# A change to a kernel

A Trainium2 kernel in raw Bass. Each change is traced through the code before it is run; then its result is given, and at the end why.

## The inputs

From the reference program:

~~~python
kernel_name = 'mk_prb_d1_jaxref_r4_01e920'
_drawn_inputs = setup_inputs
def setup_inputs(seed: int=0):
    np.random.seed(seed)
    _w = jnp.asarray
    def _L0_attn_setup():
        import jax, jax.numpy as jnp
        import numpy as np
        B, N, C = (2, 512, 256)
        H = 16
        D = C // H
        key = jax.random.key(seed)
        ks = jax.random.split(key, 5)
        s = 0.02
        return {'x': jax.random.normal(ks[0], (B, N, C), dtype=jnp.float32), 'qkv_w': jax.random.normal(ks[1], (C, 3 * C), dtype=jnp.float32) * s, 'qkv_b': jax.random.normal(ks[2], (3 * C,), dtype=jnp.float32) * s, 'proj_w': jax.random.normal(ks[3], (C, C), dtype=jnp.float32) * s, 'proj_b': jax.random.normal(ks[4], (C,), dtype=jnp.float32) * s}
    _L0_attn_in = _L0_attn_setup()
    def _L0_ffn_setup():
        import jax, jax.numpy as jnp
        import numpy as np
        DIM = 256
        HIDDEN = 768
        SCALE = 1.0 / 127.0
        def _dequant(w_int, dtype):
            return w_int.astype(dtype) * jnp.asarray(SCALE, dtype)
        key = jax.random.key(seed)
        k_x, k_g, k_u, k_d = jax.random.split(key, 4)
        x = jax.random.normal(k_x, (4, 512, DIM), dtype=jnp.float32)
        w_gate = jax.random.randint(k_g, (HIDDEN, DIM), -127, 128, dtype=jnp.int32)
        w_up = jax.random.randint(k_u, (HIDDEN, DIM), -127, 128, dtype=jnp.int32)
        w_down = jax.random.randint(k_d, (DIM, HIDDEN), -127, 128, dtype=jnp.int32)
        return {'x': x, 'w_gate': w_gate, 'w_up': w_up, 'w_down': w_down}
    _L0_ffn_in = _L0_ffn_setup()
    _d = {'L0_attn_x': _L0_attn_in['x'], 'L0_attn_qkv_w': _L0_attn_in['qkv_w'], 'L0_attn_qkv_b': _L0_attn_in['qkv_b'], 'L0_attn_proj_w': _L0_attn_in['proj_w'], 'L0_attn_proj_b': _L0_attn_in['proj_b'], 'L0_ffn_w_gate': _L0_ffn_in['w_gate'], 'L0_ffn_w_up': _L0_ffn_in['w_up'], 'L0_ffn_w_down': _L0_ffn_in['w_down']}
    _x0 = _d['L0_attn_x']
    _d['L0_attn_x'] = jax.random.normal(jax.random.fold_in(jax.random.key(seed), 1), (8, 512, 256), dtype=_x0.dtype)
    del _x0
    return _d
def setup_inputs(seed=0):
    import zlib
    import numpy as np
    out = dict(_drawn_inputs(seed))
    spreads = {}
    factors = {'L0_attn_qkv_w': 64.0,
     'L0_attn_qkv_b': 64.0,
     'L0_attn_proj_w': 64.0,
     'L0_attn_proj_b': 64.0}
    for name, (base, spread) in spreads.items():
        noise = np.random.default_rng([zlib.crc32(name.encode()), seed]).standard_normal(out[name].shape)
        drawn = base * np.exp(spread * noise) if base else spread * noise
        out[name] = jnp.asarray(drawn.astype(out[name].dtype))
    for name, factor in factors.items():
        out[name] = (out[name] * factor).astype(out[name].dtype)
    return out
~~~

## The kernel

This version passes the check below. Parts that the changes do not touch are left out, as marked.

~~~python
from contextlib import ExitStack
import concourse.bass as bass
from concourse import mybir
F32 = mybir.dt.float32
F32R = mybir.dt.float32r
I32 = mybir.dt.int32
ALU = mybir.AluOpType
ACT = mybir.ActivationFunctionType
AX_X = mybir.AxisListType.X
P = 128
ROWS = 8
TOK = 512
NT = TOK // P
C = 256
KC = C // P
HEADS = 16
HD = C // HEADS
HG = 4
NG = HEADS // HG
PAIRS = HEADS // 2
HID = 768
KH = HID // P
STEPS = NG * NT
LEAD = 6
SCALE = float(HD) ** -0.5
QUANT = 1.0 / 127.0
EPS = 1e-5
HALF = 64
STACK = 3 * HD
WITH_MAX = STACK + 2
DENSE_BANKS = 3
WARM_UP = 8
SPREADS = 2
STACK_LOADS = 8
MAX_DELAY = 1
HIGH_AT = (0, 1)
BUSY_AFTER = {"last": 4, ("o", 3): 4, ("ot", 1): 4}
STEADY = [
    (0, 2, "v", 0, 0),
    (1, 2, "v", 1, 0),
    (2, 0, "up", 4, 0), (2, 1, "max", 1, 0), (2, 2, "o", 3, -1), (2, 2, "gate", 5, 0),
    (3, 0, "ot", 1, -1), (3, 2, "up", 5, 0), (3, 2, "xn", 0, 1),
    (4, 0, "xn", 1, 1), (4, 2, "proj", 0, -1),
    (5, 0, "q", 0, 1), (5, 2, "proj", 1, -1),
    (6, 0, "k", 0, 1), (6, 1, "max", 2, 0), (6, 2, "q", 1, 1),
    (7, 0, "o", 0, 0), (7, 2, "k", 1, 1),
    (8, 2, "down", 0, 0),
    (9, 0, "o", 1, 0), (9, 2, "down", 1, 0),
    (10, 1, "max", 3, 0), (10, 2, "down", 2, 0),
    (11, 0, "gate", 0, 1), (11, 2, "down", 3, 0),
    (12, 0, "up", 0, 1), (12, 2, "gate", 1, 1),
    (13, 0, "up", 1, 1), (13, 2, "o", 2, 0), (13, 2, "gate", 2, 1),
    (14, 0, "up", 2, 1), (14, 1, "max", 0, 1), (14, 2, "gate", 3, 1),
    (15, 0, "up", 3, 1), (15, 2, "ot", 0, 0), (15, 2, "gate", 4, 1),
]
WPREP = ("wgate", "wup", "wdown")
FIRST = [
    (0, 0, "xn", 0, 1), (0, 0, "xn", 1, 1), (1, 0, "q", 0, 1), (1, 2, "k", 0, 1),
    (2, 0, "wgate", 0, 1), (2, 0, "wgate", 1, 1), (2, 0, "wgate", 2, 1),
    (3, 0, "wup", 0, 1), (3, 0, "wup", 1, 1), (3, 0, "wup", 2, 1),
    (4, 0, "wdown", 0, 1), (4, 0, "wdown", 1, 1), (4, 0, "wdown", 2, 1),
    (5, 0, "q", 1, 1), (6, 0, "k", 1, 1),
    (7, 0, "gate", 0, 1), (7, 2, "up", 0, 1),
    (10, 2, "gate", 1, 1), (11, 2, "up", 1, 1),
    (12, 2, "gate", 2, 1), (13, 2, "up", 2, 1), (13, 2, "max", 0, 1),
    (14, 2, "gate", 3, 1),
    (15, 0, "up", 3, 1), (15, 2, "gate", 4, 1),
]
ON_ACT = ("xn", "q", "k", "max", "ot", "gate") + WPREP
ALL = tuple({kind for _, _, kind, _, _ in STEADY + FIRST})
SQUARES_AFTER = ("gate", 1)
DECISION_AFTER = ("max", 0)
STATS_AT = ((8, 0), (8, 2), (9, 0), (9, 2))
AVERAGE_AT = (10, 0)
HIGH_DELAY = 2
SLOTS = 3
class Row:
    def __init__(self, at, like):
        self.at, self.like = at, like
    def has(self, offset):
        return 0 <= self.like + offset < ROWS
def chunks_of(like):
    if like < 0:
        return FIRST
    return [c for c in STEADY if 0 <= like + c[4] < ROWS]
def rows_of(engine, step):
    step(Row(-1, -1))
    step(Row(0, 0))
    with engine.Fori(1, ROWS - 2) as b:
        step(Row(b, 1))
    step(Row(ROWS - 2, ROWS - 2))
    step(Row(ROWS - 1, ROWS - 1))
    step(Row(ROWS, ROWS))
PER_ROW = {kind: sum(c[2] == kind for c in STEADY) for kind in ALL}
def count(row, kinds, chunk=None, kind=None, index=None):
    like = row.like
    mine = chunks_of(like)
    if chunk is None:
        (chunk,) = [c for c in mine if c[2] == kind and c[3] == index]
    total = sum(c[2] in kinds for r in range(-1, like) for c in chunks_of(r))
    total += sum(c[2] in kinds for c in mine[:mine.index(chunk) + 1])
    return total + sum(PER_ROW[kind] for kind in kinds) * (row.at - like)
OFFSET = {c[2:4]: c[4] for c in STEADY}
def of_data(row, offset, kind, index):
    back = offset - OFFSET[kind, index]
    return count(Row(row.at + back, row.like + back), ALL, kind=kind, index=index)
def build(nc, x, qkv_w, qkv_b, proj_w, proj_b, w_gate, w_up, w_down, out):
    x_rows = x.rearrange("b (t p) c -> b p t c", p=P)
    out_rows = out.rearrange("b (t p) c -> b p t c", p=P)
    q_spread = nc.dram_tensor("q_spread", [C, 2, TOK], F32, kind="Internal").ap()
    k_spread = nc.dram_tensor("k_spread", [C, 2, TOK], F32, kind="Internal").ap()
    with ExitStack() as ctx:
        def sb(name, shape, dt=F32):
            return ctx.enter_context(nc.sbuf_tensor(name, shape, dt))
        def ps(name, shape):
            return ctx.enter_context(nc.psum_tensor(name, shape, F32))
        def sem(name):
            return ctx.enter_context(nc.semaphore(name))
        w_qkv = [sb(f"w_qkv{i}", [P, KC, 3 * C], F32R) for i in "hl"]
        w_g = [sb(f"w_g{i}", [P, KC, HID], F32R) for i in "hl"]
        w_u = [sb(f"w_u{i}", [P, KC, HID], F32R) for i in "hl"]
        w_d = [sb(f"w_d{i}", [P, KH, C], F32R) for i in "hl"]
        w_p = [sb(f"w_p{i}", [P, KC, C], F32R) for i in "hl"]
# ... lines 124 to 127 left out
        xn = sb("xn", [P, NT, C])
# ... lines 129 to 133 left out
        xn_t = [sb(f"xn_t{i}", [P, KC, TOK], F32R) for i in "hl"]
        qk_parts = [sb(f"qk_parts{i}", [P, 2, 2, TOK], F32R) for i in range(KC)]
        ot_parts = sb("ot_parts", [P, KC, 2, TOK], F32R)
# ... lines 137 to 149 left out
        hid_t = [sb(f"hid_t{i}", [P, KH, TOK], F32R) for i in "hl"]
# ... lines 151 to 176 left out
        w_low = sem("w_low")
        w_float = sem("w_float")
        squares_done = sem("squares_done")
        squares_sum = sem("squares_sum")
        exact_known = sem("exact_known")
        st_done = sem("st_done")
        exp_done = sem("exp_done")
        s_done = sem("s_done")
        max_done = sem("max_done")
        pv_done = sem("pv_done")
        o_raw_done = sem("o_raw_done")
        inv_done = sem("inv_done")
        dense_done = sem("dense_done")
        act_done = sem("act_done")
        dense_free = sem("dense_free")
        hid_high = sem("hid_high")
        hid_low = sem("hid_low")
        stats_done = sem("stats_done")
        moments_done = sem("moments_done")
        var_done = sem("var_done")
        rstd_done = sem("rstd_done")
        xn_done = sem("xn_done")
        resid_ready = sem("resid_ready")
        block = ctx.enter_context(nc.Block())
        def bank_of(row, chunk):
            return dense[(count(Row(row.like, row.like), ALL, chunk) - 1) % DENSE_BANKS]
        def chunks_at(row, step, slot):
            return [c for c in chunks_of(row.like) if c[:2] == (step, slot)]
        def pair_ahead(row, step, half):
            s = step + LEAD
            if not 0 <= STEPS * row.like + s < STEPS * ROWS:
                return None
            n = 2 * (s % NT) + half
            return s % STEPS // NT, n // NT, n % NT, 2 * (STEPS * row.at + s) + half, s // STEPS
        def score_bank(row, half):
            return st_bank if row.like == -1 and half == 1 else s_bank
        def after_scores(row, step):
            return row.like == ROWS - 1 and step >= STEPS - LEAD
        def transposed_bank(row, step, half):
            return s_bank if after_scores(row, step) and half == 1 else st_bank
        def of_row(row, offset):
            return Row(row.at + offset, row.like + offset)
        def weight_place(kind, i):
            w = {"wgate": w_g, "wup": w_u, "wdown": w_d}[kind]
            if kind == "wdown":
                return w, (slice(None), slice(2 * i, 2 * i + 2), slice(None))
            return w, (slice(None), slice(None), slice(C * i, C * (i + 1)))
        @block.sync
        def _(sp):
            def load_x(at):
                sp.dma_start(xn[:, :, :], x_rows[at]).then_inc(x_in, 16)
            def raw_weight(n, dst, src):
                sp.dma_start(dst, src).then_inc(w_in[n], 16)
            def spread_heads(row, kind, i):
                to, which = (q_spread, 0) if kind == "q" else (k_spread, 1)
                sp.wait_ge(dense_free, count(row, ALL, kind=kind, index=i))
                sp.dma_start(to[P * i:P * (i + 1)], qk_parts[i][:, which, :, :].bitcast(F32)).then_inc(spread[i], 16)
            def heads_spread(row, i):
                sp.wait_ge(bias_in, 48)
                sp.wait_ge(spread[i], 16 * SPREADS * (row.at + 2))
# ... lines 237 to 249 left out
            def step(row):
                if row.like == -1:
                    for half in range(2):
                        tiles = slice(half * NT // 2, (half + 1) * NT // 2)
                        sp.dma_start(xn[:, tiles, :], x_rows[0, :, tiles]).then_inc(x0_in[half], 16)
                    raw_weight(0, raw_qkv, qkv_w.rearrange("(k p) n -> p k n", p=P))
                    sp.dma_start(qk_bias[:, :], qkv_b[0:2 * C].rearrange("(k p) -> p k", p=P),
                                 allow_slow_non_contiguous=True).then_inc(bias_in, 16)
                    raw_weight(2, raw_g.bitcast(I32).rearrange("p (k n) -> p k n", n=C),
                               w_gate.rearrange("(k p) n -> p k n", p=P))
# ... lines 260 to 266 left out
                if row.has(2):
                    sp.wait_ge(dense_done, count(row, ALL, kind="xn", index=1))
                    load_x(row.at + 2)
                if row.has(1):
                    spread_heads(row, "q", 0)
                if row.like == ROWS:
                    for half in range(2):
                        tiles = slice(half * NT // 2, (half + 1) * NT // 2)
                        sp.wait_ge(dense_free, count(row, ALL, kind="proj", index=half))
                        sp.dma_start(out_rows[row.at - 1, :, tiles], resid[:, tiles, :]).then_inc(out_done, 16)
                    sp.wait_ge(out_done, 16 * (row.at + 1))
                elif row.has(-1):
                    sp.wait_ge(dense_free, count(row, ALL, kind="proj", index=1))
                    sp.dma_start(out_rows[row.at - 1], resid[:, :, :]).then_inc(out_done, 16)
                if row.has(1):
# ... lines 282 to 297 left out
        def _(pool):
# ... lines 299 to 306 left out
            def deviation(number):
                pool.wait_ge(moments_done, NT * (number + 1))
                nc.gpsimd.tensor_tensor(rstd[:, :], moments[:, :, 1], eps[:, :], ALU.add).then_inc(var_done, 1)
                pool.wait_ge(var_done, number + 1)
                nc.gpsimd.tensor_tensor(rstd[:, :], rstd[:, :], minus_half[:, :], ALU.pow).then_inc(rstd_done, 1)
            def normalise(number):
                pool.wait_ge(const_pool, 1)
                pool.wait_ge(rstd_done, number + 1)
                for t in range(NT):
                    nc.gpsimd.tensor_scalar(xn[:, t, :], xn[:, t, :], moments[:, t, 0:1], rstd[:, t:t + 1],
                                            ALU.subtract, ALU.mult).then_inc(xn_done, 1)
            def hidden_low(row, chunk):
                n = count(row, ("up",), chunk)
                pool.wait_ge(dense_free, count(row, ALL, chunk))
                pool.wait_ge(hid_high, n)
                m = chunk[3]
                nc.gpsimd.tensor_tensor(hid_t[1][:, m, :], hid[:, m % 2, :], hid_t[0][:, m, :].bitcast(F32),
                                        ALU.subtract).then_inc(hid_low, 1)
            def step(row):
                if row.like == -1:
                    deviation(0)
                    pool.wait_ge(dense_done, count(row, ALL, kind="wup", index=2))
                    nc.gpsimd.memset(v_ones[:, :, :, :], 1.0).then_inc(v_ones_ready, 1)
                for s in range(STEPS):
# ... lines 331 to 345 left out
        def _(act):
            def split_high(n, dst, src):
                act.wait_ge(w_in[n], 16)
                nc.scalar.activation(dst, src, ACT.Copy).then_inc(w_high, 1)
            def exp(row, s, half):
                n = 2 * (STEPS * row.at + s) + half
                act.wait_ge(st_done, n + 1)
                if half == 0 and STEPS * row.like + s >= 2:
                    act.wait_ge(pv_done, STEPS * row.at + s - 1)
                if row.like == 0 and s < 2:
                    act.wait_ge(squares_done, 3)
                nc.scalar.activation(probs[:, s % 2, 2 * half:2 * half + 2, :], transposed_bank(row, s, half)[:, :, :],
                                     ACT.Exp, scale=SCALE).then_inc(exp_done, 1)
            def take(row, chunk):
                _, _, kind, i, offset = chunk
                bank = bank_of(row, chunk)
                act.wait_ge(dense_done, count(row, ALL, chunk))
                if kind == "xn":
                    nc.scalar.activation(xn_t[0][:, i, :], bank[:, :], ACT.Copy).then_inc(act_done, 1)
                elif kind in ("q", "k"):
                    which = 0 if kind == "q" else 1
# ... lines 367 to 370 left out
                    nc.scalar.activation(qk_parts[i][:, which, HIGH_AT[which], :], bank[:, :], ACT.Identity,
                                         bias=qk_bias[:, KC * which + i:KC * which + i + 1]).then_inc(act_done, 1)
                elif kind == "max":
                    if 4 * (row.like + offset) + i >= 1:
                        act.wait_ge(max_in[(i - 1) % NG], 32 * (row.at + (1 if i else 0) + offset))
                    nc.scalar.activation(max_t[0][:, :], bank[0:HG * NT, 0:P], ACT.Copy).then_inc(act_done, 1)
                elif kind == "ot":
                    nc.scalar.activation(ot_parts[:, i, 0, :], bank[:, :], ACT.Copy).then_inc(act_done, 1)
                elif kind == "gate":
                    if count(Row(row.like, row.like), ("gate",), chunk) > 2:
                        two_before = (offset, "up", i - 2) if i >= 2 else (offset - 1, "up", i + KH - 2)
                        act.wait_ge(dense_free, of_data(row, *two_before))
                    nc.scalar.activation(gated[:, i % 2, :], bank[:, :], ACT.Tanh, scale=0.5 * QUANT).then_inc(act_done, 1)
                else:
# ... lines 385 to 387 left out
            def square_lows():
                act.wait_ge(dense_free, count(Row(-1, -1), ALL, kind="wdown", index=2))
                act.wait_ge(w_low, 3)
                for n, w in enumerate((w_g, w_u, w_d)):
                    if n:
                        act.wait_ge(squares_done, n)
                    low = w[1][:, :, :].rearrange("p k n -> p (k n)").bitcast(F32)
                    nc.scalar.activation(raw[:, 0:KH * C], low, ACT.Square,
                                         accum_out=low_squares[:, n:n + 1]).then_inc(squares_done, 1)
            def hidden_high(row, chunk):
                act.wait_ge(dense_free, count(row, ALL, chunk))
                m = chunk[3]
                nc.scalar.activation(hid_t[0][:, m, :], hid[:, m % 2, :], ACT.Copy).then_inc(hid_high, 1)
            def hidden_highs(row, at):
                for r in (of_row(row, -1), row):
                    if -1 <= r.like <= ROWS:
                        before = SLOTS * STEPS * (row.like - r.like) + at - HIGH_DELAY
                        for chunk in chunks_of(r.like):
                            if chunk[2] == "up" and SLOTS * chunk[0] + chunk[1] == before:
                                hidden_high(r, chunk)
            def maxima_taken(row, s, slot):
                if slot == 0:
                    s, slot = s - 1, SLOTS
                return [c for c in chunks_at(row, s, slot - MAX_DELAY) if c[2] == "max"]
            def load_max(row, chunk):
                g = chunk[3]
                act.wait_ge(dense_free, count(row, ALL, chunk))
                for part in range(2):
                    at = STACK + part
                    nc.scalar.dma_start(q_stack[at:at + HALF + 1:HALF, 2 * g:2 * g + 2].bitcast(F32),
                                        max_t[part][:, :].bitcast(F32)).then_inc(max_in[g], 16)
# ... lines 419 to 446 left out
        def _(dve):
            def statistics(t):
                nc.vector.bn_stats(stats[:, t, :], xn[:, t, :]).then_inc(stats_done, 1)
            def statistics_done(number):
                dve.wait_ge(stats_done, NT * (number + 1))
            def normalise_first():
                dve.wait_ge(rstd_done, 1)
                for t in range(NT):
                    nc.vector.tensor_scalar(xn[:, t, :], xn[:, t, :], moments[:, t, 0:1], rstd[:, t:t + 1],
                                            ALU.subtract, ALU.mult).then_inc(xn_done, 1)
            def average():
                for t in range(NT):
                    nc.vector.bn_aggr(moments[:, t, :], stats[:, t, :]).then_inc(moments_done, 1)
            def maxima(row, s, half):
                g, pair, qt, n, ahead = pair_ahead(row, s, half)
                dve.wait_ge(s_done, n + 1)
                nc.vector.tensor_reduce(neg_max[:, g % 2, :, NT * pair + qt], score_bank(row, half)[:, :, :], AX_X,
                                        ALU.max, negate=True).then_inc(max_done, 1)
            def take(row, chunk):
                _, _, kind, i, offset = chunk
                bank = bank_of(row, chunk)
                if kind in ON_ACT:
                    dve.wait_ge(act_done, count(row, ON_ACT, chunk))
                else:
                    dve.wait_ge(dense_done, count(row, ALL, chunk))
                if kind == "xn":
                    nc.vector.tensor_tensor(xn_t[1][:, i, :], bank[:, :], xn_t[0][:, i, :].bitcast(F32),
                                            ALU.subtract).then_inc(dense_free, 1)
                elif kind in ("q", "k"):
                    which = 0 if kind == "q" else 1
                    high = HIGH_AT[which]
                    nc.vector.scalar_tensor_tensor(qk_parts[i][:, which, 1 - high, :], bank[:, :],
                                                   qk_bias[:, KC * which + i:KC * which + i + 1],
                                                   qk_parts[i][:, which, high, :].bitcast(F32),
                                                   ALU.add, ALU.subtract).then_inc(dense_free, 1)
                elif kind == "v":
                    if i == 0 and row.has(-1):
# ... lines 484 to 487 left out
                    for u in range(2):
                        done = nc.vector.tensor_tensor(v_ones[:, 2 * i + u, :, 0:HD],
                                                       bank[:, C * u:C * (u + 1)].rearrange("p (h d) -> p h d", d=HD),
                                                       v_bias[:, :].rearrange("p (h d) -> p h d", d=HD), ALU.add)
                    done.then_inc(dense_free, 1)
                elif kind == "max":
                    nc.vector.tensor_tensor(max_t[1][:, :], bank[0:HG * NT, 0:P], max_t[0][:, :].bitcast(F32),
                                            ALU.subtract).then_inc(dense_free, 1)
                elif kind == "o":
                    heads = bank[:, :].rearrange("p (t h d) -> p t h d", t=NT, h=HG)
                    if 4 * (row.like + offset) + i >= 1:
                        dve.wait_ge(dense_free, count(row, ALL, chunk) - 1)
                    nc.vector.reciprocal(inv_sum[:, :, :], heads[:, :, :, HD]).then_inc(inv_done, 1)
                    dve.wait_ge(inv_done, 4 * (row.at + offset) + i + 1)
                    nc.vector.tensor_tensor(
                        o_norm[:, :, HG * HD * i:HG * HD * (i + 1)].rearrange("p t (h d) -> p t h d", d=HD),
                        heads[:, :, :, 0:HD], inv_sum[:, :, :].unsqueeze(3).broadcast_to([P, NT, HG, HD]),
                        ALU.mult).then_inc(dense_free, 1)
                elif kind == "ot":
                    nc.vector.tensor_tensor(ot_parts[:, i, 1, :], bank[:, :], ot_parts[:, i, 0, :].bitcast(F32),
                                            ALU.subtract).then_inc(dense_free, 1)
                elif kind == "gate":
                    nc.vector.scalar_tensor_tensor(gated[:, i % 2, :], gated[:, i % 2, :], 1.0, bank[:, :], ALU.add,
                                                   ALU.mult).then_inc(dense_free, 1)
                elif kind == "up":
                    n = count(row, ("up",), chunk)
                    if count(Row(row.like, row.like), ("up",), chunk) > 2:
                        dve.wait_ge(hid_high, n - 2)
                        dve.wait_ge(hid_low, n - 2)
                    dve.wait_ge(dense_free, of_data(row, offset, "gate", i))
                    nc.vector.scalar_tensor_tensor(hid[:, i % 2, :], bank[:, :], 0.5 * QUANT ** 3, gated[:, i % 2, :],
                                                   ALU.mult, ALU.mult).then_inc(dense_free, 1)
                elif kind == "down":
                    if i == 0:
                        dve.wait_ge(resid_ready, NT * (row.at + 1))
                    nc.vector.tensor_tensor(resid[:, i, :], bank[:, 0:C], resid[:, i, :],
                                            ALU.add).then_inc(dense_free, 1)
                elif kind == "proj":
                    if i == 0:
                        dve.wait_ge(dense_free, count(of_row(row, -1), ALL, kind="down", index=3))
                    both = resid[:, 2 * i:2 * i + 2, :]
                    nc.vector.tensor_tensor(both, bank[:, :].rearrange("p (t n) -> p t n", t=2), both,
                                            ALU.add).then_inc(dense_free, 1)
                else:
                    w, cols = weight_place(kind, i)
                    nc.vector.tensor_tensor(w[1][cols],
                                            bank[:, :].rearrange("p (a n) -> p a n", a=2),
                                            w[0][cols].bitcast(F32), ALU.subtract).then_inc(dense_free, 1)
            def split_low(n, dst, src, high):
                dve.wait_ge(w_high, n)
                nc.vector.tensor_tensor(dst, src, high.bitcast(F32), ALU.subtract).then_inc(w_low, 1)
            def to_float(n, ints):
                dve.wait_ge(w_in[n], 16)
                nc.vector.tensor_copy(ints, ints.bitcast(I32)).then_inc(w_float, 1)
# ... lines 542 to 554 left out
            def decide():
                dve.wait_ge(squares_sum, 1)
                nc.vector.tensor_scalar(all_exact[:, :], o_bank[0:1, 0:1], 0.0, None,
                                        ALU.is_equal).then_inc(exact_known, 1)
# ... lines 559 to 586 left out
        def _(pe):
            SPLIT = ((0, 0), (1, 0), (0, 1))
            STATIONARY_EXACT = ((0, 0), (0, 1))
            MOVING_EXACT = ((0, 0), (1, 0))
            def scores_t(row, s, half):
# ... lines 592 to 598 left out
                elif after_scores(row, s) and half == 1:
                    pe.wait_ge(max_done, 2 * STEPS * ROWS)
                elif STEPS * row.like + s > 0 or half > 0:
                    pe.wait_ge(exp_done, n)
                else:
                    pe.wait_ge(max_done, 2 * LEAD)
                for r in range(2):
                    rows = slice(HALF * r, HALF * r + WITH_MAX)
                    done = nc.tensor.matmul(transposed_bank(row, s, half)[:, r, :],
                                            k_stack[rows, pair, P * kt:P * (kt + 1)], q_stack[rows, pair, :],
                                            start=True, stop=True, tile_position=(HALF * r, 0))
                done.then_inc(st_done, 1)
            def scores(row, s, half):
                g, p, qt, n, ahead = pair_ahead(row, s, half)
                pair = 2 * g + p
                if p == 0 and qt == 0:
                    pe.wait_ge(stack_in[g], 16 * STACK_LOADS * (row.at + ahead + 1))
                if row.like >= 0:
                    pe.wait_ge(max_done, n)
                elif STEPS * row.like + s + LEAD > 0:
                    pe.wait_ge(max_done, n - 1)
                for r in range(2):
                    rows = slice(HALF * r, HALF * r + STACK)
                    done = nc.tensor.matmul(score_bank(row, half)[:, r, :], q_stack[rows, pair, P * qt:P * (qt + 1)],
                                            k_stack[rows, pair, :], start=True, stop=True, tile_position=(HALF * r, 0))
                done.then_inc(s_done, 1)
            def probs_v(row, s):
                g, kt = (s - 1) % STEPS // NT, (s - 1) % NT
                n = STEPS * row.at + s
                pe.wait_ge(exp_done, 2 * n)
                if s == 1 or s == 1 + NT // 2:
                    pe.wait_ge(dense_free, count(row, ALL, kind="v", index=s // 2))
                if kt == 0 and STEPS * row.like + s > 1:
                    pe.wait_ge(o_raw_done, NG * row.at + s // NT)
                for j in range(HG):
                    done = nc.tensor.matmul(o_bank[32 * j:32 * (j + 1), :], v_ones[:, kt, HG * g + j, :],
                                            probs[:, (s - 1) % 2, j, :], start=kt == 0, stop=kt == NT - 1,
                                            tile_position=(0, 32 * j))
                done.then_inc(pv_done, 1)
            def product(bank, stationary, moving, tiles, parts=SPLIT, moving_low=None):
                for n, (a, b) in enumerate(parts):
                    if b == 1 and moving_low is not None:
                        pe.wait_ge(dense_free, moving_low)
                    for k in range(tiles):
                        done = nc.tensor.matmul(bank, stationary(a, k), moving(b, k), start=n == 0 and k == 0,
                                                stop=n == len(parts) - 1 and k == tiles - 1)
                return done
            def chunk_products(row, chunk, exact):
                _, _, kind, i, offset = chunk
                bank = bank_of(row, chunk)
                n = count(row, ALL, chunk)
                if count(Row(row.like, row.like), ALL, chunk) > DENSE_BANKS:
                    pe.wait_ge(dense_free, n - DENSE_BANKS)
                if kind == "xn":
                    if i == 0:
                        pe.wait_ge(xn_done, NT * (row.at + 2))
                    for t in range(NT):
                        done = nc.tensor.transpose(bank[:, P * t:P * (t + 1)], xn[:, t, P * i:P * (i + 1)], ident[:, :])
                elif kind in ("q", "k"):
                    if kind == "q" and i == 0:
                        pe.wait_ge(act_done, count(row, ON_ACT, kind="xn", index=1))
                    if i == 0 and row.like == -1:
                        pe.wait_ge(w_low, 1 if kind == "q" else 2)
                    base = (0 if kind == "q" else C) + P * i
                    low = count(row, ALL, kind="xn", index=1) if kind == "q" and i == 0 else None
                    done = product(bank[:, :], lambda a, k: w_qkv[a][:, k, base:base + P],
                                   lambda b, k: xn_t[b][:, k, :], KC, moving_low=low)
                elif kind == "v":
                    for u in range(2):
                        t = 2 * i + u
                        done = product(bank[:, C * u:C * (u + 1)], lambda a, k: xn_t[a][:, k, P * t:P * (t + 1)],
                                       lambda b, k: w_qkv[b][:, k, 2 * C:3 * C], KC)
                elif kind == "max":
                    pe.wait_ge(max_done, 2 * NT * (NG * (row.at + offset) + i + 1))
                    done = nc.tensor.transpose(bank[0:HG * NT, 0:P],
                                               neg_max[:, i % 2, :, :].rearrange("p r n -> p (r n)"), ident[:, :])
                elif kind == "o":
                    pe.wait_ge(o_raw_done, NG * (row.at + offset) + i + 1)
                    for t in range(NT):
                        done = nc.tensor.transpose(bank[:, P * t:P * (t + 1)], o_raw[:, P * t:P * (t + 1)], ident[:, :])
                elif kind == "ot":
                    pe.wait_ge(dense_free, of_data(row, offset, "o", 2 * i + 1))
                    for t in range(NT):
                        done = nc.tensor.transpose(bank[:, P * t:P * (t + 1)], o_norm[:, t, P * i:P * (i + 1)],
                                                   ident[:, :])
                elif kind in ("gate", "up"):
                    w = w_g if kind == "gate" else w_u
                    if kind == "gate" and count(Row(row.like, row.like), ("gate",), chunk) == 1:
                        pe.wait_ge(dense_free, count(Row(-1, -1), ALL, kind="wup", index=2))
                    done = product(bank[:, :], lambda a, k: w[a][:, k, P * i:P * (i + 1)],
                                   lambda b, k: xn_t[b][:, k, :], KC, STATIONARY_EXACT if exact else SPLIT)
                elif kind == "down":
                    if i == 0:
                        pe.wait_ge(hid_high, KH * (row.at + 1))
                        pe.wait_ge(hid_low, KH * (row.at + 1))
                    done = product(bank[:, 0:C], lambda a, k: hid_t[a][:, k, P * i:P * (i + 1)],
                                   lambda b, k: w_d[b][:, k, :], KH, MOVING_EXACT if exact else SPLIT)
                elif kind == "proj":
                    if i == 0:
                        pe.wait_ge(dense_free, count(row, ALL, kind="ot", index=1))
                    for u in range(2):
                        t = 2 * i + u
                        done = product(bank[:, C * u:C * (u + 1)], lambda a, k: ot_parts[:, k, a, P * t:P * (t + 1)],
                                       lambda b, k: w_p[b][:, k, :], KC)
                elif kind == "wdown":
                    pe.wait_ge(w_float, 3)
                    d = raw_d.rearrange("p (k n) -> p k n", n=HID)
                    for t in range(4):
                        m, c = 2 * i + t // 2, t % 2
                        done = nc.tensor.transpose(bank[:, P * t:P * (t + 1)], d[:, c, P * m:P * (m + 1)], ident[:, :])
                else:
                    pe.wait_ge(w_float, 1 if kind == "wgate" else 2)
                    w = (raw_g if kind == "wgate" else raw_u).rearrange("p (k n) -> p k n", n=C)
                    for t in range(4):
                        c, m = t // 2, 2 * i + t % 2
                        done = nc.tensor.transpose(bank[:, P * t:P * (t + 1)], w[:, m, P * c:P * (c + 1)], ident[:, :])
                done.then_inc(dense_done, 1)
            def sum_squares():
                pe.wait_ge(squares_done, 3)
                for n in range(3):
                    done = nc.tensor.matmul(o_bank[0:1, 0:1], minus_half[:, 0:1], low_squares[:, n:n + 1],
                                            start=n == 0, stop=n == 2)
                done.then_inc(squares_sum, 1)
            def stay_busy(turns):
                for _ in range(turns):
                    nc.tensor.transpose(st_bank[:, 0, 0:P], ident[:, :], ident[:, :])
            def chunks(row, s, slot, exact):
                for chunk in chunks_at(row, s, slot):
                    chunk_products(row, chunk, exact)
                    if row.like == ROWS:
                        stay_busy(BUSY_AFTER.get(chunk[2:4], 0))
                    if row.like == -1 and chunk[2:4] == ("xn", 1):
                        stay_busy(8)
                    if row.like == -1 and chunk[2:4] == DECISION_AFTER:
                        sum_squares()
            def pairs(row, s, half):
                if row.has(0):
                    scores_t(row, s, half)
                if pair_ahead(row, s, half):
                    scores(row, s, half)
            def step(row, exact):
                for s in range(STEPS):
                    chunks(row, s, 0, exact)
                    pairs(row, s, 0)
                    if 0 < STEPS * row.like + s <= STEPS * ROWS:
                        probs_v(row, s)
                        if row.like == ROWS:
                            stay_busy(BUSY_AFTER["last"])
                    chunks(row, s, 1, exact)
                    pairs(row, s, 1)
                    chunks(row, s, 2, exact)
            def rows_from_0(exact):
                step(Row(0, 0), exact)
                with pe.Fori(1, ROWS - 2) as b:
                    step(Row(b, 1), exact)
                step(Row(ROWS - 2, ROWS - 2), exact)
                step(Row(ROWS - 1, ROWS - 1), exact)
                step(Row(ROWS, ROWS), exact)
# ... lines 757 to 767 left out
_INS = ["L0_attn_x", "L0_attn_qkv_w", "L0_attn_qkv_b", "L0_attn_proj_w", "L0_attn_proj_b",
        "L0_ffn_w_gate", "L0_ffn_w_up", "L0_ffn_w_down"]
def kernel(**inputs):
# ... lines 771 to 776 left out
    for name in _INS:
        a = _np.ascontiguousarray(inputs[name])
        arrays[f"in_{name}"] = a
        args.append(nc.dram_tensor(f"in_{name}", a.shape, _mybir.dt.from_np(a.dtype), kind="ExternalInput").ap())
    out = nc.dram_tensor("out_0", (ROWS, TOK, C), F32, kind="ExternalOutput").ap()
# ... lines 782 to 785 left out
~~~

## The check

Each version is built for the chip and then run in the instruction-level simulator with its race detector on. The run must end, and the outputs must be finite and agree with the reference within bounds. A version can fail by a data race, a semaphore race, a deadlock, NaN or inf, wrong values, a read of memory that it has not written, or a refusal by the build. The simulator fills memory that was never written with NaN and refuses most reads of bytes that still belong to an earlier tile. The race detector takes semaphore waits and drains, with what follows from them, as order. Queue order serves between TensorE's matmuls and transposes, except in the row-tile case below; on another engine it does not order a compute instruction's write after an earlier compute instruction's read, whatever the distance. It also counts as data races, when nothing orders them, two engines on one PSUM bank and 32-partition quadrant, reads included; two matmuls from different row tiles of one tiling mode into one bank and quadrant; and two Pool instructions in which different Q7 cores both read or both write the same 16 partitions, the cores being counted from each operand's start partition. A wait on an engine's compute instruction covers its earlier compute instructions. Most reads of SBUF or PSUM bytes last written under another tensor's name are refused, padding included.

## Change 1, to the kernel above

~~~diff
--- before.py
+++ after.py
@@ -36,23 +36,44 @@
 HIGH_AT = (0, 1)
 BUSY_AFTER = {"last": 4, ("o", 3): 4, ("ot", 1): 4}
 STEADY = [
-    (0, 2, "v", 0, 0),
-    (1, 2, "v", 1, 0),
-    (2, 0, "up", 4, 0), (2, 1, "max", 1, 0), (2, 2, "o", 3, -1), (2, 2, "gate", 5, 0),
-    (3, 0, "ot", 1, -1), (3, 2, "up", 5, 0), (3, 2, "xn", 0, 1),
-    (4, 0, "xn", 1, 1), (4, 2, "proj", 0, -1),
-    (5, 0, "q", 0, 1), (5, 2, "proj", 1, -1),
-    (6, 0, "k", 0, 1), (6, 1, "max", 2, 0), (6, 2, "q", 1, 1),
-    (7, 0, "o", 0, 0), (7, 2, "k", 1, 1),
-    (8, 2, "down", 0, 0),
-    (9, 0, "o", 1, 0), (9, 2, "down", 1, 0),
-    (10, 1, "max", 3, 0), (10, 2, "down", 2, 0),
-    (11, 0, "gate", 0, 1), (11, 2, "down", 3, 0),
-    (12, 0, "up", 0, 1), (12, 2, "gate", 1, 1),
-    (13, 0, "up", 1, 1), (13, 2, "o", 2, 0), (13, 2, "gate", 2, 1),
-    (14, 0, "up", 2, 1), (14, 1, "max", 0, 1), (14, 2, "gate", 3, 1),
-    (15, 0, "up", 3, 1), (15, 2, "ot", 0, 0), (15, 2, "gate", 4, 1),
+    (0, 2, "v", 0, 0), (1, 0, "v", 1, 0),
+    (1, 1, "o", 3, -1), (1, 2, "gate", 4, 0), (2, 0, "up", 4, 0),
+    (2, 1, "max", 1, 0), (2, 2, "ot", 1, -1), (2, 2, "gate", 5, 0), (3, 0, "up", 5, 0),
+    (3, 1, "xn", 0, 1), (3, 2, "xn", 1, 1),
+    (4, 2, "proj", 0, -1), (5, 0, "proj", 1, -1),
+    (5, 1, "o", 0, 0), (5, 2, "q", 0, 1), (6, 0, "k", 0, 1),
+    (6, 1, "max", 2, 0), (6, 2, "q", 1, 1), (7, 0, "k", 1, 1),
+    (8, 2, "down", 0, 0), (9, 0, "down", 1, 0),
+    (9, 1, "o", 1, 0), (10, 1, "max", 3, 0),
+    (10, 2, "down", 2, 0), (11, 0, "down", 3, 0),
+    (11, 2, "gate", 0, 1), (12, 0, "up", 0, 1),
+    (12, 2, "gate", 1, 1), (13, 0, "up", 1, 1),
+    (13, 1, "o", 2, 0), (13, 2, "gate", 2, 1), (14, 0, "up", 2, 1),
+    (14, 1, "max", 0, 1), (14, 2, "gate", 3, 1), (15, 0, "up", 3, 1),
+    (15, 2, "ot", 0, 0),
 ]
+WORK = [
+    (0, 2, "v", 0, 1, 0),
+    (1, 1, "o", 3, None, 0), (1, 2, "gate", 4, None, 0),
+    (2, 1, "max", 1, None, 0), (2, 1, "ot", 1, None, 0), (2, 2, "gate", 5, None, 0),
+    (3, 1, "xn", 0, None, 0), (3, 1, "xn", 1, None, 0), (3, 2, "proj", 0, 0, 0),
+    (4, 2, "proj", 0, 1, 0),
+    (5, 1, "o", 0, None, 0), (5, 2, "q", 0, None, 0),
+    (6, 1, "max", 2, None, 0), (6, 2, "q", 1, None, 0),
+    (7, 2, "down", 0, 0, 0),
+    (8, 2, "down", 0, 1, 0),
+    (9, 1, "o", 1, None, 0), (9, 2, "down", 2, 0, 0),
+    (10, 1, "max", 3, None, 0), (10, 2, "down", 2, 1, 0),
+    (11, 2, "gate", 0, None, 0),
+    (12, 2, "gate", 1, None, 0),
+    (13, 1, "o", 2, None, 0), (13, 2, "gate", 2, None, 0),
+    (14, 1, "max", 0, None, 0), (14, 2, "gate", 3, None, 0),
+    (15, 1, "ot", 0, None, 0), (15, 2, "v", 0, 0, 1),
+]
+TOGETHER = {
+    ("v", 0): ("v", 1), ("q", 0): ("k", 0), ("q", 1): ("k", 1), ("proj", 0): ("proj", 1),
+    ("down", 0): ("down", 1), ("down", 2): ("down", 3), **{("gate", i): ("up", i) for i in range(KH)},
+}
 WPREP = ("wgate", "wup", "wdown")
 FIRST = [
     (0, 0, "xn", 0, 1), (0, 0, "xn", 1, 1), (1, 0, "q", 0, 1), (1, 2, "k", 0, 1),
@@ -61,11 +82,12 @@
     (4, 0, "wdown", 0, 1), (4, 0, "wdown", 1, 1), (4, 0, "wdown", 2, 1),
     (5, 0, "q", 1, 1), (6, 0, "k", 1, 1),
     (7, 0, "gate", 0, 1), (7, 2, "up", 0, 1),
-    (10, 2, "gate", 1, 1), (11, 2, "up", 1, 1),
-    (12, 2, "gate", 2, 1), (13, 2, "up", 2, 1), (13, 2, "max", 0, 1),
-    (14, 2, "gate", 3, 1),
-    (15, 0, "up", 3, 1), (15, 2, "gate", 4, 1),
+    (10, 2, "gate", 1, 1), (11, 0, "up", 1, 1),
+    (12, 2, "gate", 2, 1), (13, 0, "up", 2, 1), (13, 2, "max", 0, 1),
+    (14, 2, "gate", 3, 1), (15, 0, "up", 3, 1),
 ]
+FIRST_WORK = [(s, slot, kind, i, None, 0) for s, slot, kind, i, _ in FIRST if kind not in ("k", "up")]
+FIRST_WORK.append((15, 2, "v", 0, 0, 1))
 ON_ACT = ("xn", "q", "k", "max", "ot", "gate") + WPREP
 ALL = tuple({kind for _, _, kind, _, _ in STEADY + FIRST})
 SQUARES_AFTER = ("gate", 1)
@@ -100,6 +122,10 @@
     total = sum(c[2] in kinds for r in range(-1, like) for c in chunks_of(r))
     total += sum(c[2] in kinds for c in mine[:mine.index(chunk) + 1])
     return total + sum(PER_ROW[kind] for kind in kinds) * (row.at - like)
+def count_together(row, kind, index):
+    mine = [c[2:4] for c in chunks_of(row.like) if c[2:4] in TOGETHER]
+    total = sum(c[2:4] in TOGETHER for r in range(-1, row.like) for c in chunks_of(r))
+    return total + mine.index((kind, index)) + 1 + len(TOGETHER) * (row.at - row.like)
 OFFSET = {c[2:4]: c[4] for c in STEADY}
 def of_data(row, offset, kind, index):
     back = offset - OFFSET[kind, index]
@@ -187,6 +213,7 @@
         o_raw_done = sem("o_raw_done")
         inv_done = sem("inv_done")
         dense_done = sem("dense_done")
+        half_done = sem("half_done")
         act_done = sem("act_done")
         dense_free = sem("dense_free")
         hid_high = sem("hid_high")
@@ -202,6 +229,8 @@
             return dense[(count(Row(row.like, row.like), ALL, chunk) - 1) % DENSE_BANKS]
         def chunks_at(row, step, slot):
             return [c for c in chunks_of(row.like) if c[:2] == (step, slot)]
+        def named(row, kind, i):
+            return [c for c in chunks_of(row.like) if c[2:4] == (kind, i)]
         def pair_ahead(row, step, half):
             s = step + LEAD
             if not 0 <= STEPS * row.like + s < STEPS * ROWS:
@@ -635,39 +664,84 @@
                                             probs[:, (s - 1) % 2, j, :], start=kt == 0, stop=kt == NT - 1,
                                             tile_position=(0, 32 * j))
                 done.then_inc(pv_done, 1)
-            def product(bank, stationary, moving, tiles, parts=SPLIT, moving_low=None):
-                for n, (a, b) in enumerate(parts):
-                    if b == 1 and moving_low is not None:
-                        pe.wait_ge(dense_free, moving_low)
-                    for k in range(tiles):
-                        done = nc.tensor.matmul(bank, stationary(a, k), moving(b, k), start=n == 0 and k == 0,
-                                                stop=n == len(parts) - 1 and k == tiles - 1)
+            def product(terms, half, low=None):
+                for (stationary, moving, bank), first, last, moves_low in terms:
+                    if low is not None and moves_low and half == 0:
+                        pe.wait_ge(dense_free, low)
+                        low = None
+                    done = []
+                    for r in range(2):
+                        c = (r + half) % 2
+                        rows = slice(HALF * r, HALF * (r + 1))
+                        done.append(nc.tensor.matmul(bank[c], stationary[c][rows], moving[c][rows],
+                                                     start=first and half == 0, stop=last and half == 1,
+                                                     tile_position=(HALF * r, 0)))
                 return done
-            def chunk_products(row, chunk, exact):
-                _, _, kind, i, offset = chunk
+            def terms_of(banks, stationary, moving, tiles, parts=SPLIT, column=0, columns=1):
+                return [(([stationary(c, a, k) for c in range(2)], [moving(c, b, k) for c in range(2)], banks),
+                         column == n == k == 0,
+                         column == columns - 1 and n == len(parts) - 1 and k == tiles - 1, b == 1)
+                        for n, (a, b) in enumerate(parts) for k in range(tiles)]
+            def bank_free(row, chunk):
+                if count(Row(row.like, row.like), ALL, chunk) > DENSE_BANKS:
+                    pe.wait_ge(dense_free, count(row, ALL, chunk) - DENSE_BANKS)
+            def two_chunks(row, kind, i, half, exact):
+                (one,), (two,) = named(row, kind, i), named(row, *TOGETHER[kind, i])
+                banks = [bank_of(row, c) for c in (one, two)]
+                if half != 1:
+                    bank_free(row, two)
+                whole = [b[:, :] for b in banks]
+                low = None
+                if kind == "q":
+                    if i == 0:
+                        pe.wait_ge(act_done, count(row, ON_ACT, kind="xn", index=1))
+                        low = count(row, ALL, kind="xn", index=1)
+                    if i == 0 and row.like == -1:
+                        pe.wait_ge(w_low, 2)
+                    terms = terms_of(whole, lambda c, a, k: w_qkv[a][:, k, C * c + P * i:C * c + P * (i + 1)],
+                                     lambda c, b, k: xn_t[b][:, k, :], KC)
+                elif kind == "v":
+                    terms = []
+                    for u in range(2):
+                        terms += terms_of([b[:, C * u:C * (u + 1)] for b in banks],
+                                          lambda c, a, k: xn_t[a][:, k, P * (2 * c + u):P * (2 * c + u + 1)],
+                                          lambda c, b, k: w_qkv[b][:, k, 2 * C:3 * C], KC, column=u, columns=2)
+                elif kind == "gate":
+                    if row.like == -1 and i == 0:
+                        pe.wait_ge(dense_free, count(row, ALL, kind="wup", index=2))
+                    terms = terms_of(whole, lambda c, a, k: (w_g, w_u)[c][a][:, k, P * i:P * (i + 1)],
+                                     lambda c, b, k: xn_t[b][:, k, :], KC, STATIONARY_EXACT if exact else SPLIT)
+                elif kind == "down":
+                    if i == 0 and half == 0:
+                        pe.wait_ge(hid_high, KH * (row.at + 1))
+                        pe.wait_ge(hid_low, KH * (row.at + 1))
+                    terms = terms_of([b[:, 0:C] for b in banks],
+                                     lambda c, a, k: hid_t[a][:, k, P * (i + c):P * (i + c + 1)],
+                                     lambda c, b, k: w_d[b][:, k, :], KH, MOVING_EXACT if exact else SPLIT)
+                else:
+                    if half == 0:
+                        pe.wait_ge(dense_free, count(row, ALL, kind="ot", index=1))
+                    terms = []
+                    for u in range(2):
+                        terms += terms_of([b[:, C * u:C * (u + 1)] for b in banks],
+                                          lambda c, a, k: ot_parts[:, k, a, P * (2 * c + u):P * (2 * c + u + 1)],
+                                          lambda c, b, k: w_p[b][:, k, :], KC, column=u, columns=2)
+                if half != 1:
+                    for done in product(terms, 0, low):
+                        done.then_inc(half_done, 1)
+                if half != 0:
+                    pe.wait_ge(half_done, 2 * count_together(row, kind, i))
+                    product(terms, 1)[1].then_inc(dense_done, 2)
+            def transposes(row, kind, i):
+                (chunk,) = named(row, kind, i)
+                offset = chunk[4]
                 bank = bank_of(row, chunk)
-                n = count(row, ALL, chunk)
-                if count(Row(row.like, row.like), ALL, chunk) > DENSE_BANKS:
-                    pe.wait_ge(dense_free, n - DENSE_BANKS)
+                bank_free(row, chunk)
                 if kind == "xn":
                     if i == 0:
                         pe.wait_ge(xn_done, NT * (row.at + 2))
                     for t in range(NT):
                         done = nc.tensor.transpose(bank[:, P * t:P * (t + 1)], xn[:, t, P * i:P * (i + 1)], ident[:, :])
-                elif kind in ("q", "k"):
-                    if kind == "q" and i == 0:
-                        pe.wait_ge(act_done, count(row, ON_ACT, kind="xn", index=1))
-                    if i == 0 and row.like == -1:
-                        pe.wait_ge(w_low, 1 if kind == "q" else 2)
-                    base = (0 if kind == "q" else C) + P * i
-                    low = count(row, ALL, kind="xn", index=1) if kind == "q" and i == 0 else None
-                    done = product(bank[:, :], lambda a, k: w_qkv[a][:, k, base:base + P],
-                                   lambda b, k: xn_t[b][:, k, :], KC, moving_low=low)
-                elif kind == "v":
-                    for u in range(2):
-                        t = 2 * i + u
-                        done = product(bank[:, C * u:C * (u + 1)], lambda a, k: xn_t[a][:, k, P * t:P * (t + 1)],
-                                       lambda b, k: w_qkv[b][:, k, 2 * C:3 * C], KC)
                 elif kind == "max":
                     pe.wait_ge(max_done, 2 * NT * (NG * (row.at + offset) + i + 1))
                     done = nc.tensor.transpose(bank[0:HG * NT, 0:P],
@@ -681,25 +755,6 @@
                     for t in range(NT):
                         done = nc.tensor.transpose(bank[:, P * t:P * (t + 1)], o_norm[:, t, P * i:P * (i + 1)],
                                                    ident[:, :])
-                elif kind in ("gate", "up"):
-                    w = w_g if kind == "gate" else w_u
-                    if kind == "gate" and count(Row(row.like, row.like), ("gate",), chunk) == 1:
-                        pe.wait_ge(dense_free, count(Row(-1, -1), ALL, kind="wup", index=2))
-                    done = product(bank[:, :], lambda a, k: w[a][:, k, P * i:P * (i + 1)],
-                                   lambda b, k: xn_t[b][:, k, :], KC, STATIONARY_EXACT if exact else SPLIT)
-                elif kind == "down":
-                    if i == 0:
-                        pe.wait_ge(hid_high, KH * (row.at + 1))
-                        pe.wait_ge(hid_low, KH * (row.at + 1))
-                    done = product(bank[:, 0:C], lambda a, k: hid_t[a][:, k, P * i:P * (i + 1)],
-                                   lambda b, k: w_d[b][:, k, :], KH, MOVING_EXACT if exact else SPLIT)
-                elif kind == "proj":
-                    if i == 0:
-                        pe.wait_ge(dense_free, count(row, ALL, kind="ot", index=1))
-                    for u in range(2):
-                        t = 2 * i + u
-                        done = product(bank[:, C * u:C * (u + 1)], lambda a, k: ot_parts[:, k, a, P * t:P * (t + 1)],
-                                       lambda b, k: w_p[b][:, k, :], KC)
                 elif kind == "wdown":
                     pe.wait_ge(w_float, 3)
                     d = raw_d.rearrange("p (k n) -> p k n", n=HID)
@@ -723,13 +778,19 @@
                 for _ in range(turns):
                     nc.tensor.transpose(st_bank[:, 0, 0:P], ident[:, :], ident[:, :])
             def chunks(row, s, slot, exact):
-                for chunk in chunks_at(row, s, slot):
-                    chunk_products(row, chunk, exact)
+                for step_at, slot_at, kind, i, half, ahead in (FIRST_WORK if row.like == -1 else WORK):
+                    table = of_row(row, ahead)
+                    if (step_at, slot_at) != (s, slot) or table.like > ROWS or not named(table, kind, i):
+                        continue
+                    if (kind, i) in TOGETHER:
+                        two_chunks(table, kind, i, half, exact)
+                    else:
+                        transposes(table, kind, i)
                     if row.like == ROWS:
-                        stay_busy(BUSY_AFTER.get(chunk[2:4], 0))
-                    if row.like == -1 and chunk[2:4] == ("xn", 1):
+                        stay_busy(BUSY_AFTER.get((kind, i), 0))
+                    if row.like == -1 and (kind, i) == ("xn", 1):
                         stay_busy(8)
-                    if row.like == -1 and chunk[2:4] == DECISION_AFTER:
+                    if row.like == -1 and (kind, i) == DECISION_AFTER:
                         sum_squares()
             def pairs(row, s, half):
                 if row.has(0):
~~~

### Trace

1. The diff, hunk by hunk.
- `STEADY` is reordered and moves gate 4 from offset 1 to 0. New are `WORK` (PE issue order) and `TOGETHER` (pairs of chunks).
- `FIRST` loses gate 4 and moves two ups. `FIRST_WORK` drops k and up and adds the next row's v half.
- `count_together` counts pairs; semaphore `half_done` and helper `named` are new.
- `product`, `terms_of`, `bank_free`, `two_chunks` and `transposes` replace `chunk_products`: contractions split into two 64-row tiles over two dense banks.
- The old gate/up, down and proj branches go, their waits moving into `two_chunks`.
- `chunks` on PE walks the work lists.

2. Row tiles and banks. In half 0, `c = (r + half) % 2` sends row tile 0 to bank[0] and row tile 1 to bank[1]; half 1 swaps them. Can two row tiles meet in one bank? Each half's tiles write different banks. Between halves stands `pe.wait_ge(half_done, 2 * count_together(row, kind, i))`, and the last matmul of each tile increments `half_done`. The PSUM page requires software to keep row tiles off one bank, and this wait does so.

3. `half_done` values. A full row has v, gate4, gate5, proj0, q0, q1, down0, down2 and gate0–3: 12 pairs, equal to `len(TOGETHER)`. The first row has q0, q1 and gate0–3, 6 pairs, so row 0's v waits for 2*7 = 14. Its half 0 is issued at (15, 2) of row -1, after 12 increments, giving 14. Row 0 lacks proj: 11 pairs, 17 in total; row 1's v waits 36, and row 0's (15, 2) half supplies 35 and 36. For trip b the table row is `Row(b+1, 2)`, adding 12*(b-1). The sequence agrees.

4. Accumulation. `start=first and half == 0` occurs once per bank. For v and proj, `column == n == k == 0` starts only at column 0; columns 256–511 then find their written-bits clear and overwrite, and later terms add. Half 1 never starts. The PSUM page gives `first_mm` the whole bank, so a second start would have damaged column 0's later additions. None occurs. Each bank receives rows 0–63 and 64–127 of every term, the full contraction.

5. Chunk order against completion order. STEADY has v0 v1 o3 gate4 up4 max1 ot1 gate5 up5 xn0 xn1 proj0 proj1 o0 q0 k0 max2 q1 k1 down0 down1 o1 max3 down2 down3 gate0 up0 gate1 up1 o2 gate2 up2 max0 gate3 up3 ot0. WORK completes in that order, including max3 before down2's half 1. The final `then_inc(dense_done, 2)` sits on the r=1 matmul; matmuls complete in program order by the TensorE page, so it covers r=0 too. Consumers use `wait_ge`, hence skipping an odd value is harmless.

6. Banks across an open pair. Does max3 hit down2's open banks? They are three consecutive numbers modulo 3, hence different banks. `bank_free(two)` for down3 waits for o1, issued at (9, 1). The v half at (15, 2) waits for up3, which DVE takes at (15, 0); no chunk comes between its halves. The row has 36 chunks, divisible by 3, so `bank_of` of like 2 equals that of like 1.

7. Do the moved positions make a cycle? Pair waits checked: up4 needs v1 (1,0); up5 needs max1 (2,1); xn1 needs gate5 (2,2); proj1 needs xn0 (3,1); k0 needs proj1 (5,0); k1 needs k0 (6,0); down1 needs q1; up0 needs down2; up1 needs gate0; up2 needs up1; up3 needs up2 (14,0). Every one is issued earlier on PE. The o chunks at (1,1), (5,1), (9,1) and (13,1) need the `o_raw_done` value that `probs_v` of the same step has already awaited. The order inside the DVE and ACT steps is left out; the printed slots are consistent with these.

8. gate4 at offset 0. `of_data(row, 0, "up", 2)` gives back -1, and FIRST holds up2 for row 0. For trip b it uses like b=1 minus 1, i.e. row 0's list; the 4 missing offset -1 chunks all precede up2, so 32 chunks with the earlier index equals the full-row count. Next gate0 asks `of_data(row, 0, "up", 4)`, back 0. First-row ups are 4, row 0 adds 2: hid counts reach `KH*1` before down. Consistent.

9. Data hazards. ACT writes `xn_t[0]` only after xn's `dense_done`, behind gate5 and v half 1 on PE. q0 waits for `act_done` of xn1 and, at the first low term, `dense_free` of xn1; half 1, v and gate follow on the same queue. `hid_t` is rewritten only through up0's `dense_free`, after down2's half 1. proj half 0 waits for ot1 and half 1 follows. The first v half comes after `sum_squares`, whose `squares_done` depends on `w_low` 3.

10. Removed or changed waits. q0 of row -1 now needs `w_low` 2 where it needed 1. Could DVE do `split_low(2)` only after taking q0? That order is in lines left out (prepare, step), so nothing is claimed. ACT's part likewise. The gate wait on wup 2 stays, now only for row -1.

11. Last row. `Row(ROWS, ROWS)` has o3, ot1, proj0 and proj1; WORK finds them by `named`, skips v, and `table.like > ROWS` skips row 9. `stay_busy` writes `st_bank` after the last `probs_v` waited for all exp.

12. Operand legality. Stationary is 64 rows by 128 columns and moving 64 rows by 256 or 512, at partitions 0 and 64 with matching tile positions, as the score matmuls already have. Every operand is an existing tensor.

13. Weighing: the riskiest new access is row tile 1 writing bank[0] in half 1, closed by the `half_done` wait on both tiles. The unseen `w_low` order is the remaining deadlock risk, ahead of any race. The forecast is a pass.

Verdict before the run: it passes the check (chance of passing: 77 in 100).

### Result

The version passed the check. It also gave the right result on a Trainium2 chip.

## Why change 1 passed

A near version failed with a data race:

~~~text
PsumBankConflict: PSUM bank conflict (core 0): PE WRITE(dense0) and the earlier PE WRITE(dense0) both use PSUM bank 5, partitions 0-31, and nothing orders them: the earlier instruction is PE instruction #50 and engine PE is only synchronized with PE instructions through #40. PSUM collision: two Tensor Engine matmuls from different row tiles (stationary operands at SBUF partitions 64 and 0, tiling mode 64x128) write the same PSUM bank quadrant (partitions 0-127 and 0-127) without ordering. The PE array runs different row tiles of one tiling mode concurrently; on trn2 this is NRT error 1004 (PSUM_COLLISION) at 4 or more fp32 columns per matmul and silently wrong sums at 1-2 columns.
[cut]
~~~

From that version to this one:

~~~diff
--- before.py
+++ after.py
@@ -123,4 +123,8 @@
     total += sum(c[2] in kinds for c in mine[:mine.index(chunk) + 1])
     return total + sum(PER_ROW[kind] for kind in kinds) * (row.at - like)
+def count_together(row, kind, index):
+    mine = [c[2:4] for c in chunks_of(row.like) if c[2:4] in TOGETHER]
+    total = sum(c[2:4] in TOGETHER for r in range(-1, row.like) for c in chunks_of(r))
+    return total + mine.index((kind, index)) + 1 + len(TOGETHER) * (row.at - row.like)
 OFFSET = {c[2:4]: c[4] for c in STEADY}
 def of_data(row, offset, kind, index):
@@ -210,4 +214,5 @@
         inv_done = sem("inv_done")
         dense_done = sem("dense_done")
+        half_done = sem("half_done")
         act_done = sem("act_done")
         dense_free = sem("dense_free")
@@ -661,24 +666,20 @@
                 done.then_inc(pv_done, 1)
             def product(terms, half, low=None):
-                if half is not None:
-                    middle = len(terms) // 2
-                    terms = terms[:middle] if half == 0 else terms[middle:]
-                waited = False
-                for term in terms:
-                    (stationary, moving, bank), first, last, moves_low = term
-                    if low is not None and moves_low and not waited:
+                for (stationary, moving, bank), first, last, moves_low in terms:
+                    if low is not None and moves_low and half == 0:
                         pe.wait_ge(dense_free, low)
-                        waited = True
-                    for turn in range(2):
-                        for r in range(2):
-                            c = (r + turn) % 2
-                            rows = slice(HALF * r, HALF * (r + 1))
-                            done = nc.tensor.matmul(bank[c], stationary[c][rows], moving[c][rows],
-                                                    start=first and turn == 0, stop=last and turn == 1,
-                                                    tile_position=(HALF * r, 0))
+                        low = None
+                    done = []
+                    for r in range(2):
+                        c = (r + half) % 2
+                        rows = slice(HALF * r, HALF * (r + 1))
+                        done.append(nc.tensor.matmul(bank[c], stationary[c][rows], moving[c][rows],
+                                                     start=first and half == 0, stop=last and half == 1,
+                                                     tile_position=(HALF * r, 0)))
                 return done
-            def terms_of(banks, stationary, moving, tiles, parts=SPLIT):
+            def terms_of(banks, stationary, moving, tiles, parts=SPLIT, column=0, columns=1):
                 return [(([stationary(c, a, k) for c in range(2)], [moving(c, b, k) for c in range(2)], banks),
-                         n == 0 and k == 0, n == len(parts) - 1 and k == tiles - 1, b == 1)
+                         column == n == k == 0,
+                         column == columns - 1 and n == len(parts) - 1 and k == tiles - 1, b == 1)
                         for n, (a, b) in enumerate(parts) for k in range(tiles)]
             def bank_free(row, chunk):
@@ -705,5 +706,5 @@
                         terms += terms_of([b[:, C * u:C * (u + 1)] for b in banks],
                                           lambda c, a, k: xn_t[a][:, k, P * (2 * c + u):P * (2 * c + u + 1)],
-                                          lambda c, b, k: w_qkv[b][:, k, 2 * C:3 * C], KC)
+                                          lambda c, b, k: w_qkv[b][:, k, 2 * C:3 * C], KC, column=u, columns=2)
                 elif kind == "gate":
                     if row.like == -1 and i == 0:
@@ -725,8 +726,11 @@
                         terms += terms_of([b[:, C * u:C * (u + 1)] for b in banks],
                                           lambda c, a, k: ot_parts[:, k, a, P * (2 * c + u):P * (2 * c + u + 1)],
-                                          lambda c, b, k: w_p[b][:, k, :], KC)
-                done = product(terms, half, low)
+                                          lambda c, b, k: w_p[b][:, k, :], KC, column=u, columns=2)
+                if half != 1:
+                    for done in product(terms, 0, low):
+                        done.then_inc(half_done, 1)
                 if half != 0:
-                    done.then_inc(dense_done, 2)
+                    pe.wait_ge(half_done, 2 * count_together(row, kind, i))
+                    product(terms, 1)[1].then_inc(dense_done, 2)
             def transposes(row, kind, i):
                 (chunk,) = named(row, kind, i)
~~~

The easiest place to break is a dense bank that both row tiles must write. Each pair contracts partitions 0-63 and 64-127 as separate row tiles, so each of its two banks needs a contribution from both.

With `c = (r + half) % 2`, half 0 sends row tile 0 to `bank[0]` and row tile 1 to `bank[1]`; half 1 swaps them. Between the halves stands `pe.wait_ge(half_done, 2 * count_together(row, kind, i))`. The last matmul of each tile in half 0 carries the increment, so both tiles are complete before a bank changes tile.

The near version swapped on every term, through `for turn in range(2)`, with no wait. Its message reports a PE write of `dense0` from stationary partitions 64 against one from 0, with PE synchronised only through #40 when the earlier write is #50. The message does not name the chunk; likely it is one term's two turns. The rule is in the message, the stated check and the PSUM page: TensorE queue order does not protect different row tiles of one tiling mode in one bank and quadrant.

Finishing half 0 for all terms also keeps both columns of `v` and `proj` open, so the start flag is limited by `column == n == k == 0`. A second start would clear the whole bank's bits before half 1 adds.

The trace in hindsight. Step 2 decided it, naming the `half_done` wait; steps 3 and 4 support it. The counts recompute: 6 pairs, then 11, so 14, 17 and 36, and 12 pairs and 36 chunks in a full row.

Step 7 is false for one case: "the `o_raw_done` value that `probs_v` of the same step has already awaited". In `Row(ROWS, ROWS)` step 1 gives 129, above 128, so `probs_v` is not issued there; o3 relies on its own wait for 32. The bank waits listed in steps 6 and 7 are those of a full row: for row 0 the v half waits for gate3, up4 for v0, up5 for up4 and k0 for xn1, because row -1 has no ot0 and row 0 has no o3, ot1, proj0 or proj1. These chunks too are issued earlier on PE. Step 10's "now only for row -1" names no change, since the old test for a gate count of 1 already held only for gate 0 of row -1.

Steps 7 and 10 left DVE and ACT order open, since those lines are left out. The pass settles for the simulated run that no cycle arises there, the `w_low` wait of 2 included.

To carry over. When a TensorE contraction is split into row tiles that accumulate into the same bank and quadrant, check for a completion wait or an explicit drain that covers both tiles before the banks change tile, and for a start flag that is raised only once per bank and quadrant while any column there is still open.
